# A change to a kernel

A Trainium2 kernel in raw Bass. Each change is traced through the code before it is run; then its result is given, and at the end why.

## The inputs

From the reference program:

~~~python
kernel_name = 'mk_vit_tower_d1_tok_img768_r4_dde462'
~~~

The reference program's inputs, by name, type and shape:

~~~text
x: float32 [2, 3, 64, 64]
L0_tok_ln_gamma: float32 [144]
L0_tok_ln_beta: float32 [144]
L0_tok_W: float32 [144, 192]
L0_tok_b: float32 [192]
L0_attn_W_attn: float32 [192, 576]
L0_attn_b_attn: float32 [576]
L0_attn_W_proj: float32 [192, 192]
L0_attn_b_proj: float32 [192]
L0_ffn_router_w: float32 [192, 4]
L0_ffn_router_b: float32 [4]
L0_ffn_w1: float32 [4, 192, 192]
L0_ffn_b1: float32 [4, 192]
L0_ffn_w2: float32 [4, 192, 192]
L0_ffn_b2: float32 [4, 192]
~~~

## The kernel

This version passes the check below. Parts that the changes do not touch are left out, as marked.

~~~python
import concourse.bass as bass
from concourse import mybir
from contextlib import ExitStack
def vit_tower(nc, x, tok_gamma, tok_beta, tok_w, tok_b, w_attn, b_attn, w_proj, b_proj,
              router_w, router_b, w1, b1, w2, b2, out):
    fp32 = mybir.dt.float32
    fp32r = mybir.dt.float32r
    bf16 = mybir.dt.bfloat16
    ALU = mybir.AluOpType
    ACT = mybir.ActivationFunctionType
    AX = mybir.AxisListType
    P = 128
    B, C, IMG, _ = x.shape
# ... lines 14 to 17 left out
    KINDS = 3
    FK = ROWS * PATCH
    F = KINDS * FK
    FB = F - P
    D = tok_w.shape[1]
    DB = D - P
    S = G * G
    TPB = S // P
    NT = B * TPB
    TOK = B * S
    H = 12
    HS = D // H
    HG = 4
    NG = H // HG
    UNITS = B * NG
    PAIRS = H // 2
    SLOT = 4 * HS
    NE, HID = router_w.shape[1], w1.shape[2]
    NH = NE * HID
# ... lines 37 to 39 left out
    SCALE = float(HS) ** -0.5
    MASKED = -1e30
    START = 36
    FILL = {("tok_t", 1): 2, ("tok", 1): 13, ("x2_t", 1): 2}
    STEADY = {("qkv", 3): (("pv", 0), 4)}
    BEFORE = {("qkv", 2): 3}
    OFF = float(2 ** 30)
    ctx = ExitStack()
    with ctx:
        def sb(name, shape, dt=fp32):
            return ctx.enter_context(nc.sbuf_tensor(name, shape, dt))
        def sem(name):
            return ctx.enter_context(nc.semaphore(name))
        img = sb("img", [B * G, ROWS, IMG])
        img_up = sb("img_up", [B * G, ROWS, IMG])
        first_up = img_up[0:B, :, :].rearrange("i (c r) w -> i c r w", c=C)
        patches = sb("patches", [B * G, G, F])
        tokens = sb("tokens", [P, NT, F])
# ... lines 58 to 61 left out
        qkvw = sb("qkvw", [P, 3, 3 * D])
        qkvw_hi = sb("qkvw_hi", [P, 3, 3 * D], fp32r)
        qkvw_lo = sb("qkvw_lo", [P, 2, 3 * D], fp32r)
        rw = sb("rw", [P, 3, NE])
        rw_hi = sb("rw_hi", [P, 3, NE], fp32r)
        rw_lo = sb("rw_lo", [P, 2, NE], fp32r)
        w1_sb = sb("w1_sb", [P, 3, NH])
        w1_hi = sb("w1_hi", [P, 3, NH], fp32r)
        w1_lo = sb("w1_lo", [P, 2, NH], fp32r)
# ... lines 71 to 74 left out
        r_bias = sb("r_bias", [2, NE], fp32r)
        projw = sb("projw", [P, NG, TPB, D])
        projb = sb("projb", [P, D])
        w2_sb = sb("w2_sb", [P, HC, D])
        b2_sb = sb("b2_sb", [NE, D])
        b2_hi = sb("b2_hi", [NE, D], fp32r)
        b2_lo = sb("b2_lo", [NE, D], fp32r)
# ... lines 82 to 85 left out
        expert_rows = sb("expert_rows", [NE + 2, NH])
        hid_rows = sb("hid_rows", [NE + 2, NH], fp32r)
        ones_r = sb("ones_r", [2, P], fp32r)
        ones = sb("ones", [P, TPB + 1, HS])
# ... lines 90 to 92 left out
        first_wins = sb("first_wins", [P, TPB, NE])
        stats = sb("stats", [P, NT, 6])
        mv = sb("mv", [P, NT, 2])
        var_eps = sb("var_eps", [P, NT])
        rstd = sb("rstd", [P, NT])
        xn = sb("xn", [P, NT, D])
        xs = sb("xs", [P, NT, 2, D], fp32r)
# ... lines 100 to 102 left out
        h = sb("h", [P, NT, D])
        halves = sb("halves", [P, 2, 2 * H, 4, HS], fp32r)
        qk_t = sb("qk_t", [P, NG, 4, TOK], fp32r)
        v_aug = sb("v_aug", [P, NT, 2 * H + 1, HS])
        neg_max = sb("neg_max", [P, 2, TPB, HG])
        max_parts = sb("max_parts", [P, 2, TPB, 2, 2, SLOT], fp32r)
        probs = sb("probs", [P, 2, HG * (S + P)])
        recip = sb("recip", [P, 2, P])
        ctx_t = sb("ctx_t", [P, B, NG, P])
        best = sb("best", [P, NT])
        tie = sb("tie", [P, NT, NE])
        onehot = sb("onehot", [P, NT, NE])
        onehot_t = sb("onehot_t", [NE, TOK], fp32r)
        others_t = sb("others_t", [NE + 2, TOK], fp32r)
        hidden = sb("hidden", [P, B, HC, S])
        skip = sb("skip", [P, NT, D])
        result = sb("result", [P, NT, D])
# ... lines 120 to 130 stand in the diff
            "more 2, mask 3, mask 4, more 3, mask 5, y 2, y 3").split(","))]
        BIG_STAGES = ("qkv", "turn", "scores", "expo", "x3_t", "hidden")
        SMALL_STAGES = ("tok_t", "tok", "x2_t", "max_t", "pv", "proj", "route", "onehot_t", "y")
        BIG = [use for use in ORDER if use[0] in BIG_STAGES]
        def small_bank(use):
            if use[0] in ("tok_t", "tok", "x2_t", "y"):
                return use[1] % 2
            return int(use[0] == "pv" and use[1] not in (NG, UNITS - 1) or
                       use in (("max_t", UNITS - 1), ("route", 0), ("onehot_t", 0)))
# ... lines 140 to 142 left out
            n = BIG.index(what)
            return n % 2, n // 2
        def small_use(what):
            w = 0 if what in SMALL[0] else 1
            return w, SMALL[w].index(what)
        img_in, up_in, zero_in = sem("img_in"), sem("up_in"), sem("zero_in")
        first_in = sem("first_in")
        pad_done = sem("pad_done")
        patches_done = sem("patches_done")
# ... lines 152 to 158 stand in the diff
        ones_set = sem("ones_set")
        ftb_full, ftb_done = sem("ftb_full"), sem("ftb_done")
        stats_done, aggr_done = sem("stats_done"), sem("aggr_done")
        dve_step = sem("dve_step")
        pool_step = sem("pool_step")
        var_done = sem("var_done")
        rstd_done = sem("rstd_done")
        xn_done = sem("xn_done")
        ft_done, x2t_done, x3t_done = sem("ft_done"), sem("x2t_done"), sem("x3t_done")
        hi_done, lo_done = sem("hi_done"), sem("lo_done")
        turn_full = sem("turn_full")
        turned = [sem(f"turned{g}") for g in range(NG)]
        max_split = sem("max_split")
        maxt_done = sem("maxt_done")
        slots_set = sem("slots_set")
        exp_done = sem("exp_done")
        causal_done = sem("causal_done")
        pv_out = sem("pv_out")
# ... lines 177 to 183 stand in the diff
        hid_set = sem("hid_set")
        bias_zero, bias_hi, hid_b1 = sem("bias_zero"), sem("bias_hi"), sem("hid_b1")
        xhi_done, xlo_done = sem("xhi_done"), sem("xlo_done")
        even_scores, even_shifted = sem("even_scores"), sem("even_shifted")
        onehot_done, onehott_done = sem("onehot_done"), sem("onehott_done")
        hidden_done = sem("hidden_done")
        skip_done = sem("skip_done")
        result_done = sem("result_done")
# ... lines 192 to 194 left out
        h_in, h_out, logit_in, max_done = sem("h_in"), sem("h_out"), sem("logit_in"), sem("max_done")
        warm_set, recip_done, proj_zero = sem("warm_set"), sem("recip_done"), sem("proj_zero")
        block = ctx.enter_context(nc.Block())
        def cols(t):
            return slice(P * t, P * t + P)
        def regroup(queue, t):
            i0 = B * (G // TPB) * (t % TPB) + t // TPB
            queue.dma_start(tokens[:, t, :],
                            patches[i0:i0 + B * (G // TPB) - 1:B, :, :]).then_inc(tokens_in[t], 16)
        def load_chunks(queue, dst, rows, done, blocks=1):
            for c, p0, r0, r1 in ((0, 0, 0, P), (1, 0, P, D), (1, DB, 0, DB), (2, 0, DB, D)):
                d = dst[p0:p0 + r1 - r0, c, :]
                if blocks > 1:
                    d = d.rearrange("d (e n) -> d e n", e=blocks)
                queue.dma_start(d, rows(slice(r0, r1))).then_inc(done, 16)
        @block.sync
        def _(sp):
            x_rows = x.rearrange("b c (i r) w -> b i c (r w)", r=PATCH)
            for b in range(B):
                sp.dma_start(img[b:B * G:B, :, :].rearrange("i (c r) w -> i c (r w)", c=C),
                             x_rows[b]).then_inc(img_in, 16)
            sp.dma_start(first_up[:, :, SHIFT:PATCH, :], x[:, :, 0:SHIFT, :]).then_inc(first_in, 16)
            planes = tok_w.rearrange("(q c) n -> c q n", c=F // 16)
            sp.dma_start(tokw_a[:], planes[0:P // 16]).then_inc(tokw_in, 16)
            sp.dma_start(tokw_b[0:FB, :], planes[P // 16:]).then_inc(tokw_in, 16)
            sp.wait_ge(patches_done, 4)
            for t in (0, 2):
# ... lines 222 to 227 stand in the diff
                             bias_parts[:, i, 0:NB1].bitcast(fp32)).then_inc(bias_rows, 16)
                sp.dma_start(r_bias[i:i + 1, :].bitcast(fp32),
# ... lines 230 to 240 stand in the diff
                for i in range(TPB):
                    p0 = HS * (TPB * j + i)
                    sp.dma_start(projw[p0:p0 + HS, :, i, :], heads[j]).then_inc(projw_in, 16)
            sp.wait_ge(hid_set, 1)
            for i in range(2):
                sp.dma_start(hid_rows[NE + i:NE + i + 1, :].bitcast(fp32),
                             bias_parts[:, i, NB1:NB1 + NB2].bitcast(fp32)).then_inc(hid_b1, 16)
            for t in range(NT):
                sp.wait_ge(result_done, t + 1)
                sp.dma_start(out[t // TPB, cols(t % TPB), :], result[:, t, :]).then_inc(out_done, 16)
            sp.wait_ge(out_done, 16 * NT)
        @block.gpsimd
        def _(pool):
            step = [0]
            def link(ins):
                step[0] += 1
                ins.then_inc(pool_step, 1)
                pool.wait_ge(pool_step, step[0])
            link(nc.gpsimd.memset(ident[:], 0.0))
            link(nc.gpsimd.affine_select(out=ident[:], in_=ident[:], compare_op=ALU.not_equal, fill=1.0,
                                         base=0, pattern=[[-1, P]], channel_multiplier=1))
            nc.gpsimd.tensor_copy(ident_b[:], ident[:]).then_inc(idents, 1)
            link(nc.gpsimd.memset(minus_half[:], -0.5))
            link(nc.gpsimd.memset(later[:], 0.0))
            nc.gpsimd.affine_select(out=later[:], in_=later[:], compare_op=ALU.is_ge, fill=MASKED,
# ... lines 266 to 271 stand in the diff
                pool.dma_start(bias_in[:, 0:NB1], b_attn.rearrange("(p c) -> p c", c=NB1)).then_inc(bias_loaded, 16)
                pool.dma_start(bias_in[:, NB1:NB1 + NB2],
                               b1.rearrange("e n -> (e n)").rearrange("(p c) -> p c", c=NB2)).then_inc(bias_loaded, 16)
                pool.dma_start(bias_in[0:NE, NB1 + NB2:], router_b.rearrange("(p c) -> p c", c=1))\
# ... lines 276 to 281 stand in the diff
                pool.wait_ge(var_done, n_rstd[0])
                s = slice(TPB * b, TPB * b + TPB)
                nc.gpsimd.tensor_tensor(rstd[:, s], var_eps[:, s], minus_half[:], ALU.pow).then_inc(rstd_done, 1)
            def causal(u):
                pool.wait_ge(exp_done, u + 1)
                on = probs[:, u % 2, 0:HG * S].rearrange("p (g q) -> p g q", g=HG)[:, :, 0:P]
                off = probs[:, u % 2, HG * S:].rearrange("p (g q) -> p g q", g=HG)
                for blk in (on, off):
                    nc.gpsimd.affine_select(out=blk, in_=blk, compare_op=ALU.is_ge, fill=0.0, base=0,
                                            pattern=[[0, HG], [1, P]], channel_multiplier=-1)\
                        .then_inc(causal_done, 1)
            def skips(b):
                pool.wait_ge(xn_done, 2 * NT + TPB * b + TPB)
# ... lines 295 to 342 stand in the diff
        @block.scalar
        def _(act):
            def affine_in(n, vec):
                planes = vec.rearrange("(q c a) -> c q a", c=F // 16, a=1)
                with nc.allow_non_contiguous_dma(reason="a small vector"):
                    act.dma_start(gb_a[:, n:n + 1], planes[0:P // 16]).then_inc(gb_in, 16)
                    act.dma_start(gb_b[0:FB, n:n + 1], planes[P // 16:]).then_inc(gb_in, 16)
            for b in range(B):
                rows = x[b, :, SHIFT:IMG - SHIFT, :].rearrange("c (i r) w -> i c (r w)", r=PATCH)
                act.dma_start(img_up[B + b:B * G:B, :, :].rearrange("i (c r) w -> i c (r w)", c=C),
# ... lines 353 to 359 left out
            def small_in(what):
                w, n = small_use(what)
                act.wait_ge(small_full[w], n + 1)
                return w
            def tok_turned(t):
                w = small_in(("tok_t", t))
                nc.scalar.activation(ft_a[:, cols(t)], small[w][:, 0:P], ACT.Identity, bias=gb_a[:, 1:2],
                                     scale=gb_a[:, 0:1]).then_inc(ft_done, 1)
            def turned_copy(t):
                w = small_in(("x2_t", t))
                nc.scalar.activation(xt[:, :, cols(t)], small[w][:, 0:3 * P].rearrange("p (c q) -> p c q", c=3),
                                     ACT.Copy).then_inc(x2t_done, 1)
            def x_high(n):
                for t in range(TPB * (n % B), TPB * (n % B) + TPB):
                    act.wait_ge(xn_done, NT * (1 + n // B) + t + 1)
                    nc.scalar.activation(xs[:, t, 0, :], xn[:, t, :], ACT.Copy).then_inc(xhi_done, 1)
            def split_high(t):
                a, n = big_use(("qkv", t))
                act.wait_ge(qk_full, t + 1)
                if t >= 2:
                    a2, n2 = big_use(("turn", t - 2))
                    act.wait_ge(big_full[a2], n2 + 1)
                q = big[a][:, 0:D].rearrange("p (n d) -> p n d", n=H)
                k = big[a][:, D:2 * D].rearrange("p (n d) -> p n d", n=H)
                nc.scalar.activation(halves[:, t % 2, 0:H, 1:3, :], q.unsqueeze(2).to_broadcast([P, H, 2, HS]),
                                     ACT.Copy).then_inc(hi_done, 1)
                nc.scalar.activation(halves[:, t % 2, H:2 * H, 1:4:2, :],
                                     k.unsqueeze(2).to_broadcast([P, H, 2, HS]), ACT.Copy).then_inc(hi_done, 1)
            def values_in(t):
                a, n = big_use(("qkv", t))
                act.wait_ge(big_full[a], n + 1)
                v = big[a][:, 512:512 + D].rearrange("p (n d) -> p n d", n=H)
                nc.scalar.activation(v_aug[:, t, 1:2 * H:2, :], v, ACT.Copy).then_inc(v_done, 1)
            def turned_halves(t):
                a, m = big_use(("turn", t))
                for g in (0, 2):
# ... lines 396 to 399 left out
                    nc.scalar.activation(qk_t[:, g, :, cols(t)],
                                         big[a][:, 512 * g:512 * g + 512].rearrange("p (n q) -> p n q", n=4),
                                         ACT.Copy).then_inc(turned[g], 1)
            def max_rows(u):
                w = small_in(("max_t", u))
                b, g = u // NG, u % NG
                for r0 in (0, SLOT):
                    nc.scalar.activation(qk_t[r0:r0 + 2, g, 0:2, S * b:S * b + S],
                                         small[w][r0:r0 + 2, :].rearrange("p (n q) -> p n q", n=2),
                                         ACT.Copy).then_inc(maxt_done, 1)
            def exps(u):
                a, n = big_use(("expo", u))
                act.wait_ge(big_full[a], n + 1)
                if u >= 2:
                    w, m = small_use(("pv", u - 2))
                    act.wait_ge(small_full[w], m + 1)
                nc.scalar.activation(probs[:, u % 2, :], big[a][:, :], ACT.Exp, scale=SCALE).then_inc(exp_done, 1)
            def gelu(n):
                b, c = n // (HC // 2), n % (HC // 2) * 2
                a, _ = big_use(("hidden", b))
# ... lines 420 to 423 left out
            def qkvw_high(c):
                nc.scalar.activation(qkvw_hi[:, c, :], qkvw[:, c, :], ACT.Copy).then_inc(qkvw_hi_done, 1)
            act.wait_ge(gb_in, 16 * 4)
            act.wait_ge(ones_set, 2)
            for stage, n in ORDER:
                if stage == "tok_t":
                    tok_turned(n)
                if (stage, n) == ("tok_t", 1):
# ... lines 432 to 450 stand in the diff
                if stage == "x2_t":
                    turned_copy(n)
                if stage == "qkv":
                    split_high(n)
                if stage == "v":
                    values_in(n)
                if stage == "turn":
                    turned_halves(n)
                if stage == "max_t":
                    max_rows(n)
                if stage == "expo":
                    exps(n)
                if stage == "x3_t":
                    a, m = big_use(("x3_t", n))
                    act.wait_ge(big_full[a], m + 1)
                    for i in range(TPB):
                        nc.scalar.activation(xt[:, :, cols(TPB * n + i)],
                                             big[a][:, 512 * i:512 * i + 3 * P].rearrange("p (c q) -> p c q", c=3),
                                             ACT.Copy).then_inc(x3t_done, 1)
# ... lines 470 to 472 left out
        def _(dve):
            step = [0]
            def link(ins):
                step[0] += 1
                ins.then_inc(dve_step, 1)
                dve.wait_ge(dve_step, step[0])
            def small_in(what):
                w, n = small_use(what)
                dve.wait_ge(small_full[w], n + 1)
                return w
            def big_in(what):
                a, n = big_use(what)
                dve.wait_ge(big_full[a], n + 1)
                return a
            nc.vector.memset(warm[:], 0.0).then_inc(warm_set, 1)
            nc.vector.memset(first_up[:, :, 0:SHIFT, :], 0.0).then_inc(zero_in, 1)
            nc.vector.memset(patches[:, 0, 2 * FK:3 * FK], 0.0).then_inc(pad_done, 1)
# ... lines 490 to 495 stand in the diff
            nc.vector.tensor_copy(patch_view(0), img[:].rearrange("p r (j c) -> p j r c", c=PATCH))\
                .then_inc(patches_done, 1)
            nc.vector.tensor_copy(
                patch_view(2, 1),
                img[:, :, SHIFT:IMG - SHIFT].rearrange("p r (j c) -> p j r c", c=PATCH)).then_inc(patches_done, 1)
            dve.wait_ge(pad_done, 1)
            nc.vector.tensor_copy(patch_view(2)[:, 0, :, SHIFT:PATCH], img[:, :, 0:SHIFT]).then_inc(patches_done, 1)
            dve.wait_ge(up_in, 16 * B)
# ... lines 504 to 506 left out
                .then_inc(patches_done, 1)
            n_rstd = [0]
            stats_of = [0]
            def variances(b, eps):
                ts = range(TPB * b, TPB * b + TPB)
                stats_of[0] += TPB
                dve.wait_ge(stats_done, stats_of[0])
                for t in ts:
                    nc.vector.bn_aggr(mv[:, t, :], stats[:, t, :]).then_inc(aggr_done, 1)
# ... lines 516 to 526 stand in the diff
                dve.wait_ge(hi_done, 2 * t + 2)
                q = big[a][:, 0:D].rearrange("p (n d) -> p n d", n=H)
                k = big[a][:, D:2 * D].rearrange("p (n d) -> p n d", n=H)
                for x_, rows, hi, lo in ((q, slice(0, H), 1, 3), (k, slice(H, 2 * H), 1, 2)):
                    nc.vector.tensor_tensor(halves[:, t % 2, rows, lo, :], x_, halves[:, t % 2, rows, hi, :].bitcast(fp32),
                                            ALU.subtract).then_inc(lo_done, 1)
            def turned_halves(t):
                a, _ = big_use(("turn", t))
                dve.wait_ge(turn_full, 2 * t + 2)
                nc.vector.tensor_copy(qk_t[:, 1, :, cols(t)],
                                      big[a][:, 512:2 * 512].rearrange("p (n q) -> p n q", n=4)).then_inc(turned[1], 1)
            def maxima(u):
                a = big_in(("scores", u))
                if u >= 2:
                    w, n = small_use(("max_t", u - 2))
# ... lines 542 to 551 left out
                high, low = (max_parts[:, p, :, :, :, c].rearrange("p i n o -> p i o n") for c in range(2))
                link(nc.vector.tensor_copy(high, whole))
                nc.vector.tensor_tensor(low, whole, high.bitcast(fp32), ALU.subtract).then_inc(max_split, 1)
            def context(u):
                w = small_in(("pv", u))
                nc.vector.reciprocal(recip[:, u % 2, :], small[w][:, P:2 * P]).then_inc(recip_done, 1)
                dve.wait_ge(recip_done, u + 1)
                nc.vector.tensor_tensor(ctx_t[:, u // NG, u % NG, :], small[w][:, 0:P], recip[:, u % 2, :],
                                        ALU.mult).then_inc(pv_out, 1)
            def attention_out(b):
                w = small_in(("proj", b))
                dve.wait_ge(h_biased, b + 1)
                s = slice(TPB * b, TPB * b + TPB)
                nc.vector.tensor_tensor(h[:, s, :], small[w][:, 0:TPB * D].rearrange("p (t d) -> p t d", t=TPB),
                                        h[:, s, :], ALU.add).then_inc(h_out, 1)
# ... lines 567 to 569 left out
            def route(b):
                w = small_in(("route", b))
                s = slice(TPB * b, TPB * b + TPB)
                logit = small[w][:, 0:TPB * NE].rearrange("p (t e) -> p t e", t=TPB)
                top = best[:, s].unsqueeze(2).to_broadcast([P, TPB, NE])
                link(nc.vector.tensor_reduce(best[:, s], logit, AX.X, ALU.max))
                nc.vector.tensor_tensor(tie[:, s, :], logit, top, ALU.is_equal).then_inc(logit_in, 1)
                dve.wait_ge(logit_in, b + 1)
                link(nc.vector.tensor_tensor(tie[:, s, :], tie[:, s, :], first_wins[:], ALU.mult))
                link(nc.vector.tensor_reduce(best[:, s], tie[:, s, :], AX.X, ALU.max))
                nc.vector.tensor_tensor(onehot[:, s, :], tie[:, s, :], top, ALU.is_equal)\
                    .then_inc(onehot_done, 1)
            def onehot_rows(b):
                w = small_in(("onehot_t", b))
                s = slice(S * b, S * b + S)
                dve.wait_ge(others_set, 1)
                nc.vector.tensor_scalar(others_t[0:NE, s], small[w][0:NE, 0:S], 1.0, None,
                                        ALU.subtract).then_inc(onehott_done, 1)
                nc.vector.tensor_copy(onehot_t[:, s], small[w][0:NE, 0:S]).then_inc(onehott_done, 1)
            def last_sum(t):
                w = small_in(("y", t))
                dve.wait_ge(skip_done, t // TPB + 1)
                nc.vector.tensor_tensor(result[:, t, :], small[w][:, 0:D], skip[:, t, :],
                                        ALU.add).then_inc(result_done, 1)
            nc.vector.memset(v_aug[:, :, 0:2 * H + 1:2, :], 0.0).then_inc(ones_set, 1)
# ... lines 595 to 597 left out
            nc.vector.tensor_tensor(bias_parts[:, 1, :], bias_in[:], bias_parts[:, 0, :].bitcast(fp32),
                                    ALU.subtract).then_inc(bias_split, 1)
            nc.vector.memset(ones_r[:].bitcast(fp32), 1.0).then_inc(ones_set, 1)
            def tok_turned(t):
                dve.wait_ge(gb_in, 16 * 4)
                dve.wait_ge(ones_set, 1)
                dve.wait_ge(ftb_full, t + 1)
                nc.vector.tensor_scalar(ft_b[0:FB, cols(t)], big[1][0:FB, 512 * (t % 2):512 * (t % 2) + P],
                                        gb_b[:, 0:1], gb_b[:, 1:2], ALU.mult, ALU.add).then_inc(ftb_done, 1)
            for b in range(B):
                for t in (TPB * b, TPB * b + 1):
                    dve.wait_ge(tokens_in[t], 16)
# ... lines 610 to 616 stand in the diff
                    nc.vector.bn_stats(stats[:, n, :], small[w][:, 0:D]).then_inc(stats_done, 1)
                if stage == "proj":
                    attention_out(n)
# ... lines 620 to 641 stand in the diff
                        nc.vector.tensor_tensor(xs[:, t, 1, :], xn[:, t, :], xs[:, t, 0, :].bitcast(fp32),
# ... lines 643 to 650 stand in the diff
                    nc.vector.tensor_copy(hid_rows[:], expert_rows[:]).then_inc(hid_set, 1)
                if stage == "low":
                    split_low(n)
                if stage == "turn":
                    turned_halves(n)
                if stage == "scores":
                    if n == 0:
                        dve.wait_ge(consts, 4)
                    maxima(n)
                if stage == "pv":
# ... lines 661 to 668 left out
        def _(pe):
            def read_by(what):
                stage, n = what
                return {
                    "tok_t": (ft_done, n + 1), "tok": (h_in, n + 1), "x2_t": (x2t_done, n + 1),
                    "qkv": (lo_done, 2 * n + 2), "turn": (turned[0], n + 1),
                    "scores": (max_done, 2 * n + 2), "max_t": (maxt_done, 2 * n + 2),
                    "expo": (exp_done, n + 1), "pv": (pv_out, n + 1),
# ... lines 677 to 681 left out
            def ready(what):
                w, n = small_use(what)
# ... lines 684 to 686 left out
            def big_ready(what):
                a, n = big_use(what)
                if n:
                    last = BIG[2 * (n - 1) + a]
                    pe.wait_ge(*read_by(last))
                    if last[0] == "qkv":
                        pe.wait_ge(v_done, last[1] + 1)
                    if last[0] == "turn":
# ... lines 695 to 699 left out
            def turn_tokens(t):
                w = ready(("tok_t", t))
                nc.tensor.transpose(small[w][:, 0:P], xn[:, t, 0:P], ident[:]).then_inc(small_full[w], 1)
                if t >= 2:
                    pe.wait_ge(ftb_done, t - 1)
                nc.tensor.transpose(big[1][0:FB, 512 * (t % 2):512 * (t % 2) + P], xn[:, t, P:F], ident[:])\
# ... lines 706 to 713 left out
                return [(k, w[:, k, c0:c1]) for k, w in ((0, w_hi), (1, w_hi), (2, w_hi), (0, w_lo), (1, w_lo))]
            def rows_out(what, xa, xb, wa, wb, width):
                w = ready(what)
                t = what[1]
                mm(small[w][:, 0:width], xa[:, cols(t)], wa, stop=False)
                mm(small[w][:, 0:width], xb[:, cols(t)], wb, start=False).then_inc(small_full[w], 1)
            def qkv(t, o, c0, c1):
                a, _ = big_use(("qkv", t))
# ... lines 722 to 729 stand in the diff
                a = big_ready(("turn", t))
                pe.wait_ge(lo_done, 2 * t + 2)
                pe.wait_ge(hi_done, 2 * t + 2)
                pe.wait_ge(slots_set, 3)
                for g in range(NG):
                    for i in range(4):
                        n = PAIRS * (i // 2) + 2 * g + i % 2
                        last = nc.tensor.transpose(
                            big[a][:, 512 * g + P * i:512 * g + P * i + P].bitcast(fp32r),
                            halves[:, t % 2, 2 * n:2 * n + 2, :, :].rearrange("p n s d -> p (n s d)"), ident_r[:])
# ... lines 740 to 745 left out
            def scores(u):
                a = big_ready(("scores", u))
# ... lines 748 to 751 left out
                for area, width, q0 in areas:
                    mm(area[:, :, width - P:width], ident_b[:],
                       later[:].unsqueeze(1).to_broadcast([P, 512 // width, P]), skip_group_check=True)
                pe.wait_ge(turned[g], TPB * (b + 1))
                for n, odd, j in ((2, 0, 0), (2, 0, 1), (1, 1, 0), (0, 0, 0), (1, 1, 1), (0, 0, 1), (2, 1, 0), (2, 1, 1)):
                    area, width, q0 = areas[n]
# ... lines 758 to 760 left out
                    last = mm(area[:, (2 * odd if n == 2 else 0) + j, :], qk(hd, 0, b, q0, q0 + P),
                              qk(hd, 1, b, 0, width), start=False, skip_group_check=True)
# ... lines 763 to 765 left out
            def max_rows(u):
                w = ready(("max_t", u))
                pe.wait_ge(max_split, u + 1)
                for i in range(TPB):
                    for n in range(2):
                        c = S * n + P * i
                        last = nc.tensor.transpose(
                            small[w][0:SLOT + 2, c:c + P].bitcast(fp32r),
                            max_parts[:, u % 2, i, n, :, :].rearrange("p o s -> p (o s)")[:, 0:SLOT + 2], ident_r[:])
                last.then_inc(small_full[w], 1)
            def shifted_scores(u):
                a = big_ready(("expo", u))
# ... lines 778 to 791 left out
            def values(u):
                w = ready(("pv", u))
                b, g = u // NG, u % NG
                for of_ones in (0, 1):
                    for k, i in ((0, 0), (0, 1), (1, 1)):
                        if not of_ones:
                            pe.wait_ge(causal_done, 2 * u + k + 1)
                        for j in range(HG):
# ... lines 800 to 803 left out
                            last = mm(small[w][32 * j:32 * j + 32, P * of_ones:P * of_ones + P],
# ... lines 805 to 807 left out
            def project(b):
                w = ready(("proj", b))
                pe.wait_ge(pv_out, NG * (b + 1))
                for g in range(NG):
                    last = mm(small[w][:, 0:TPB * D], ctx_t[:, b, g, :],
                              projw[:, g, :, :].rearrange("p i n -> p (i n)"), start=(g == 0), stop=(g == NG - 1))
                last.then_inc(small_full[w], 1)
            def hidden_in(b, chunks):
                a, _ = big_use(("hidden", b))
                s = slice(S * b, S * b + S)
                for c in chunks:
                    o = big[a][:, S * c:S * c + S]
                    for n, (k, w) in enumerate(products(P * c, P * c + P, w1_hi, w1_lo)):
                        mm(o, w, xt[:, k, s], start=(c % 2 == 0 and n == 0), skip_group_check=True)
            def mask_experts(n):
                b, c0 = n // (HC // 2), n % (HC // 2) * 2
                a, _ = big_use(("hidden", b))
                pe.wait_ge(onehott_done, 2 * b + 1)
                s = slice(S * b, S * b + S)
# ... lines 827 to 830 left out
            def experts_out(t):
# ... lines 832 to 834 left out
                mm(small[w][:, 0:D], onehot_t[:, cols(t)], b2_hi[:], stop=False)
                mm(small[w][:, 0:D], onehot_t[:, cols(t)], b2_lo[:], start=False, stop=False)
                for c in range(HC):
                    if c % 2 == 0:
                        pe.wait_ge(hidden_done, (HC * b + c) // 2 + 1)
                    last = mm(small[w][:, 0:D], hidden[:, b, c, cols(t % TPB)], w2_sb[:, c, :],
# ... lines 841 to 849 left out
            for stage, n in ORDER:
                if (stage, n) in STEADY:
                    use, count = STEADY[stage, n]
                    w = ready(use)
                    for i in range(count):
                        mm(small[w][:, :], warm[:, 0:P], warm[:])
                if stage == "tok_t":
                    pe.wait_ge(xn_done, n + 1)
                    turn_tokens(n)
                if stage == "tok":
# ... lines 860 to 862 left out
                    rows_out(("tok", n), ft_a, ft_b, tokw_a[:], tokw_b[:], D)
                if stage == "x2_t":
                    w = ready(("x2_t", n))
                    pe.wait_ge(xlo_done, n + 1)
                    turn_rows(small[w], n).then_inc(small_full[w], 1)
                if stage == "qkv":
                    pe.wait_ge(qkvw_hi_done, 3)
                    pe.wait_ge(bias_rows, 16 * 4)
                    big_ready(("qkv", n))
                    if n == 1:
                        pe.wait_ge(ftb_done, NT)
                    keep_warm(BEFORE.get((stage, n), 0))
                    pe.wait_ge(x2t_done, n + 1)
                    qkv(n, 0, 0, 2 * D).then_inc(qk_full, 1)
                if stage == "v":
                    a, _ = big_use(("qkv", n))
                    qkv(n, 512, 2 * D, 3 * D).then_inc(big_full[a], 1)
                if stage == "turn":
                    turn_halves(n)
                if stage == "scores":
                    pe.wait_ge(consts, 4)
                    pe.wait_ge(ones_set, 3)
                    scores(n)
                if stage == "max_t":
                    max_rows(n)
                if stage == "expo":
                    shifted_scores(n)
                if stage == "pv":
                    values(n)
                if stage == "proj":
                    pe.wait_ge(projw_in, 16 * TPB * HG)
                    project(n)
                if stage == "x3_t":
                    a = big_ready(("x3_t", n))
                    pe.wait_ge(xlo_done, NT + TPB * (n + 1))
                    turn_rows(big[a], TPB * n)
# ... lines 899 to 905 stand in the diff
                        mm(o, ones_r[:], r_bias[:], stop=False)
                        for j, (k, rws) in enumerate(products(0, NE, rw_hi, rw_lo)):
                            last = mm(o, xt[:, k, cols(TPB * n + i)], rws, start=False, stop=(j == 4))
                    last.then_inc(small_full[w], 1)
                if stage == "onehot_t":
                    w = ready(("onehot_t", n))
                    pe.wait_ge(onehot_done, n + 1)
                    for i in range(TPB):
                        last = nc.tensor.transpose(small[w][0:NE, P * i:P * i + P], onehot[:, TPB * n + i, :],
                                                   ident[:])
                    last.then_inc(small_full[w], 1)
                if stage == "hidden":
                    pe.wait_ge(weights_hi, 5)
                    pe.wait_ge(weights_lo, 5)
                    big_ready(("hidden", n))
                    pe.wait_ge(x3t_done, 2 * n + 2)
                    hidden_in(n, (0, 1))
                if stage == "more":
                    c = 2 + 2 * (n % 2)
                    hidden_in(n // 2, (c, c + 1))
                if stage == "mask":
# ... lines 927 to 933 stand in the diff
_INS = ['x', 'L0_tok_ln_gamma', 'L0_tok_ln_beta', 'L0_tok_W', 'L0_tok_b', 'L0_attn_W_attn', 'L0_attn_b_attn',
        'L0_attn_W_proj', 'L0_attn_b_proj', 'L0_ffn_router_w', 'L0_ffn_router_b', 'L0_ffn_w1', 'L0_ffn_b1',
        'L0_ffn_w2', 'L0_ffn_b2']
def kernel(**inputs):
    import numpy as _np
    import concourse.bacc as _bacc
    from concourse import mybir as _mybir
    from concourse.bass_utils import run_bass_kernel_spmd as _run
# ... lines 942 to 951 left out
~~~

## The check

Each version is built for the chip and then run in the instruction-level simulator with its race detector on. The run must end, and the outputs must be finite and agree with the reference within bounds. A version can fail by a data race, a semaphore race, a deadlock, NaN or inf, wrong values, a read of memory that it has not written, or a refusal by the build. The simulator fills memory that was never written with NaN and refuses most reads of bytes that still belong to an earlier tile.

## Change 1, to the kernel above

~~~diff
--- before.py
+++ after.py
@@ -120,11 +120,11 @@
         big = [ctx.enter_context(nc.psum_tensor(f"big{i}", [P, 3 * 512], fp32)) for i in range(2)]
         small = [ctx.enter_context(nc.psum_tensor(f"small{i}", [P, 512], fp32)) for i in range(2)]
         ORDER = [(stage, int(n)) for stage, n in (use.split() for use in (
-            "tok_t 0, tok_t 1, tok 0, tok 1, split 0, x2_t 0, x2_t 1, tok_t 2, tok_t 3,"
-            "qkv 0, qkv 1, low 0, tok 2, tok 3, v 0, low 1, v 1, xn 1, turn 0, turn 1, split 1,"
+            "tok_t 0, tok_t 1, tok 0, tok 1, split 0, x2_t 0, x2_t 1, tok_t 2, tok_t 3, high 0, weights 0,"
+            "qkv 0, qkv 1, high 1, low 0, tok 2, tok 3, v 0, low 1, weights 1, v 1, xn 1, turn 0, turn 1, split 1,"
             "scores 0, x2_t 2, x2_t 3, qkv 2, low 2, v 2, max_t 0, scores 1, expo 0, qkv 3, low 3, v 3,"
-            "max_t 1, turn 2, scores 2, turn 3, pv 0, max_t 2, expo 1, weights 0,"
-            "scores 3, expo 2, pv 1, max_t 3, weights 1, scores 4, expo 3, pv 2, max_t 4, weights 2,"
+            "max_t 1, turn 2, scores 2, turn 3, pv 0, max_t 2, expo 1,"
+            "scores 3, expo 2, pv 1, max_t 3, scores 4, expo 3, pv 2, max_t 4, high 2,"
             "scores 5, expo 4, proj 0, max_t 5, norm 0, pv 3, split 2, expo 5, pv 4, x3_t 0, pv 5,"
             "route 0, hidden 0, onehot_t 0, proj 1, more 0, mask 0, mask 1, more 1, mask 2,"
             "norm 1, split 3, y 0, x3_t 1, y 1, route 1, hidden 1, onehot_t 1,"
@@ -152,7 +152,7 @@
         tokens_in = [sem(f"tokens_in{t}") for t in range(NT)]
         tokw_in, qkvw_in, projw_in, rw_in = sem("tokw_in"), sem("qkvw_in"), sem("projw_in"), sem("rw_in")
         projb_in, h_biased = sem("projb_in"), sem("h_biased")
-        w1_in, w2_in = sem("w1_in"), sem("w2_in")
+        w1_in, w2_in, b2_in = sem("w1_in"), sem("w2_in"), sem("b2_in")
         gb_in = sem("gb_in")
         consts = sem("consts")
         idents = sem("idents")
@@ -177,7 +177,7 @@
         qk_full = sem("qk_full")
         hidden_full = sem("hidden_full")
         v_done = sem("v_done")
-        others_set, qkvw_lo_rest = sem("others_set"), sem("qkvw_lo_rest")
+        others_set = sem("others_set")
         qkvw_hi_done, qkvw_lo_done = sem("qkvw_hi_done"), sem("qkvw_lo_done")
         weights_hi, weights_lo = sem("weights_hi"), sem("weights_lo")
         bias_loaded, bias_split, bias_rows = sem("bias_loaded"), sem("bias_split"), sem("bias_rows")
@@ -222,6 +222,8 @@
                 regroup(sp, t)
             sp.dma_start(tokw_b[FB:FB + 1, :], tok_b.rearrange("(a n) -> a n", a=1)).then_inc(tokw_in, 16)
             load_chunks(sp, qkvw, lambda r: w_attn[r], qkvw_in)
+            w1_v = w1.rearrange("e d n -> d e n")
+            load_chunks(sp, w1_sb, lambda r: w1_v[r], w1_in, NE)
             sp.wait_ge(bias_split, 1)
             for i in range(2):
                 sp.dma_start(qkv_bias[i:i + 1, :].bitcast(fp32),
@@ -230,11 +232,9 @@
                              bias_parts[0:NE, i, NB1 + NB2:].bitcast(fp32)).then_inc(bias_rows, 16)
             sp.dma_start(projb[:], b_proj.rearrange("(a n) -> a n", a=1).to_broadcast([P, D])).then_inc(projb_in, 16)
             load_chunks(sp, rw, lambda r: router_w[r], rw_in)
-            w1_v = w1.rearrange("e d n -> d e n")
-            load_chunks(sp, w1_sb, lambda r: w1_v[r], w1_in, NE)
+            sp.dma_start(b2_sb[:], b2).then_inc(b2_in, 16)
             sp.dma_start(w2_sb[:], w2.rearrange("e n d -> (e n) d").rearrange("(c p) d -> p c d", p=P))\
                 .then_inc(w2_in, 16)
-            sp.dma_start(b2_sb[:], b2).then_inc(w2_in, 16)
             sp.wait_ge(proj_zero, 1)
             heads = w_proj.rearrange("(g j d) n -> j d g n", g=NG, j=HG)
             for j in range(HG):
@@ -266,6 +266,8 @@
                                     base=0, pattern=[[-1, P]], channel_multiplier=1).then_inc(consts, 1)
             link(nc.gpsimd.memset(ones[:], 0.0))
             nc.gpsimd.memset(ones[:, 1, :], 1.0).then_inc(consts, 1)
+            for e in range(NE):
+                link(nc.gpsimd.memset(first_wins[:, :, e:e + 1], float(NE - e)))
             nc.gpsimd.memset(bias_in[:], 0.0).then_inc(bias_zero, 1)
             pool.wait_ge(bias_zero, 1)
             with nc.allow_non_contiguous_dma(reason="small vectors"):
@@ -276,6 +278,11 @@
                     .then_inc(bias_loaded, 16)
             pool.wait_ge(patches_done, 4)
             regroup(pool, 3)
+            nc.gpsimd.memset(max_parts[:].bitcast(fp32), 0.0).then_inc(consts, 1)
+            link(nc.gpsimd.memset(expert_rows[:], 0.0))
+            ev = expert_rows[:].rearrange("e (f n) -> e f n", f=NE)
+            nc.gpsimd.affine_select(out=ev, in_=ev, compare_op=ALU.not_equal, fill=OFF, base=0,
+                                    pattern=[[-1, NE], [0, HID]], channel_multiplier=1).then_inc(consts, 1)
             n_rstd = [0]
             def rstds(b):
                 n_rstd[0] += 1
@@ -295,48 +302,29 @@
                 s = slice(TPB * b, TPB * b + TPB)
                 nc.gpsimd.tensor_tensor(skip[:, s, :], h[:, s, :], xn[:, s, 0:D], ALU.add)\
                     .then_inc(skip_done, 1)
-            def low_halves(lo, w, hi, c):
-                return nc.gpsimd.tensor_tensor(lo[:, c, :], w[:, c, :], hi[:, c, :].bitcast(fp32), ALU.subtract)
+            def bias_added(b):
+                pool.wait_ge(projb_in, 16)
+                pool.wait_ge(xn_done, NT + TPB * b + TPB)
+                s = slice(TPB * b, TPB * b + TPB)
+                nc.gpsimd.tensor_tensor(h[:, s, :], h[:, s, :], projb[:].unsqueeze(1).to_broadcast([P, TPB, D]),
+                                        ALU.add).then_inc(h_biased, 1)
             rstds(0)
             rstds(1)
-            plain = halves[:].bitcast(fp32)
-            nc.gpsimd.memset(plain[:, :, 0:H, 0, :], 0.0).then_inc(slots_set, 1)
-            nc.gpsimd.memset(plain[:, :, H:2 * H, 0, 2:HS], 0.0).then_inc(slots_set, 1)
-            nc.gpsimd.memset(plain[:, :, H:2 * H, 0, 0:2], 1.0).then_inc(slots_set, 1)
             for stage, n in ORDER:
                 if stage == "expo":
                     causal(n)
                 if stage == "tok" and n % TPB == TPB - 1:
                     rstds(n // TPB)
-                    if n > TPB:
-                        nc.gpsimd.memset(projw[:], 0.0).then_inc(proj_zero, 1)
-                    if n < TPB:
-                        pool.wait_ge(qkvw_hi_done, 1)
-                        low_halves(qkvw_lo, qkvw, qkvw_hi, 0).then_inc(qkvw_lo_done, 1)
-                if stage == "qkv" and n == 0:
-                    nc.gpsimd.memset(max_parts[:].bitcast(fp32), 0.0).then_inc(consts, 1)
-                    link(nc.gpsimd.memset(expert_rows[:], 0.0))
-                    ev = expert_rows[:].rearrange("e (f n) -> e f n", f=NE)
-                    nc.gpsimd.affine_select(out=ev, in_=ev, compare_op=ALU.not_equal, fill=OFF, base=0,
-                                            pattern=[[-1, NE], [0, HID]], channel_multiplier=1).then_inc(consts, 1)
-                    for e in range(NE):
-                        link(nc.gpsimd.memset(first_wins[:, :, e:e + 1], float(NE - e)))
+                if (stage, n) == ("tok_t", 3):
+                    pool.wait_ge(x2t_done, TPB)
+                    plain = halves[:].bitcast(fp32)
+                    nc.gpsimd.memset(plain[:, :, 0:H, 0, :], 0.0).then_inc(slots_set, 1)
+                    nc.gpsimd.memset(plain[:, :, H:2 * H, 0, 2:HS], 0.0).then_inc(slots_set, 1)
+                    nc.gpsimd.memset(plain[:, :, H:2 * H, 0, 0:2], 1.0).then_inc(slots_set, 1)
+                    bias_added(0)
                 if (stage, n) == ("scores", 0):
-                    pool.wait_ge(projb_in, 16)
-                    for b in range(B):
-                        pool.wait_ge(xn_done, NT + TPB * b + TPB)
-                        s = slice(TPB * b, TPB * b + TPB)
-                        nc.gpsimd.tensor_tensor(h[:, s, :], h[:, s, :], projb[:].unsqueeze(1).to_broadcast([P, TPB, D]),
-                                                ALU.add).then_inc(h_biased, 1)
-                if (stage, n) == ("weights", 0):
-                    pool.wait_ge(weights_hi, 2)
-                    for c in range(2):
-                        low_halves(rw_lo, rw, rw_hi, c).then_inc(weights_lo, 1)
-                    nc.gpsimd.tensor_tensor(b2_lo[:], b2_sb[:], b2_hi[:].bitcast(fp32), ALU.subtract)\
-                        .then_inc(weights_lo, 1)
-                if stage == "weights" and n < 2:
-                    pool.wait_ge(weights_hi, 3 + n)
-                    low_halves(w1_lo, w1_sb, w1_hi, n).then_inc(weights_lo, 1)
+                    pool.wait_ge(xlo_done, NT)
+                    bias_added(1)
                 if stage == "proj":
                     rstds(n)
                     skips(n)
@@ -432,19 +420,19 @@
                     act.wait_ge(qkvw_in, 16 * 4)
                     qkvw_high(0)
                     qkvw_high(1)
-                if stage == "weights":
-                    if n == 0:
+                if stage == "high":
+                    act.wait_ge(w1_in, 16 * 4)
+                    nc.scalar.activation(w1_hi[:, n, :], w1_sb[:, n, :], ACT.Copy).then_inc(weights_hi, 1)
+                    if n == 1:
                         act.wait_ge(rw_in, 16 * 4)
                         nc.scalar.activation(rw_hi[:], rw[:], ACT.Copy).then_inc(weights_hi, 1)
-                        act.wait_ge(w2_in, 16 * 2)
+                        act.wait_ge(b2_in, 16)
                         nc.scalar.activation(b2_hi[:], b2_sb[:], ACT.Copy).then_inc(weights_hi, 1)
-                        act.wait_ge(w1_in, 16 * 4)
-                    nc.scalar.activation(w1_hi[:, n, :], w1_sb[:, n, :], ACT.Copy).then_inc(weights_hi, 1)
                 if stage == "split":
                     x_high(n)
                 if (stage, n) == ("split", 0):
                     qkvw_high(2)
-                if stage == "tok" and n >= TPB:
+                if stage == "tok":
                     w = small_in(("tok", n))
                     act.wait_ge(stats_done, NT + n + 1)
                     nc.scalar.activation(h[:, n, :], small[w][:, 0:D], ACT.Copy).then_inc(h_in, 1)
@@ -490,6 +478,7 @@
             nc.vector.memset(ft_b[:], 1.0).then_inc(ones_set, 1)
             dve.wait_ge(idents, 1)
             nc.vector.tensor_copy(ident_r[:], ident[:]).then_inc(idents, 1)
+            nc.vector.memset(projw[:], 0.0).then_inc(proj_zero, 1)
             def patch_view(k, j0=0):
                 return patches[:, j0:G, FK * k:FK * k + FK].rearrange("p j (r c) -> p j r c", c=PATCH)
             dve.wait_ge(img_in, 16 * B)
@@ -516,11 +505,20 @@
                 dve.wait_ge(aggr_done, stats_of[0])
                 nc.vector.tensor_scalar(var_eps[:, ts[0]:ts[-1] + 1], mv[:, ts[0]:ts[-1] + 1, 1], eps, None,
                                         ALU.add).then_inc(var_done, 1)
+            def token_rows(t):
+                return tokens[:, t, :]
+            def h_rows(t):
+                return h[:, t, :]
+            def tok_rows(t):
+                w, _ = small_use(("tok", t))
+                return small[w][:, 0:D]
+            def low_halves(lo, w, hi, c):
+                return nc.vector.tensor_tensor(lo[:, c, :], w[:, c, :], hi[:, c, :].bitcast(fp32), ALU.subtract)
             def normalise(src, b, width):
                 n_rstd[0] += 1
                 dve.wait_ge(rstd_done, n_rstd[0])
                 for t in range(TPB * b, TPB * b + TPB):
-                    nc.vector.tensor_scalar(xn[:, t, 0:width], src[:, t, :], mv[:, t, 0:1], rstd[:, t:t + 1],
+                    nc.vector.tensor_scalar(xn[:, t, 0:width], src(t), mv[:, t, 0:1], rstd[:, t:t + 1],
                                             ALU.subtract, ALU.mult).then_inc(xn_done, 1)
             def split_low(t):
                 a, _ = big_use(("qkv", t))
@@ -610,7 +608,7 @@
                     nc.vector.bn_stats(stats[:, t, :], tokens[:, t, :]).then_inc(stats_done, 1)
                 variances(b, TOK_EPS)
                 if b == 0:
-                    normalise(tokens, b, F)
+                    normalise(token_rows, b, F)
             for stage, n in ORDER:
                 if stage == "tok":
                     w = small_in(("tok", n))
@@ -620,22 +618,21 @@
                 if stage == "tok" and n % TPB == TPB - 1:
                     variances(n // TPB, EPS)
                     if n < TPB:
-                        for t in (n - 1, n):
-                            w, _ = small_use(("tok", t))
-                            nc.vector.tensor_copy(h[:, t, :], small[w][:, 0:D]).then_inc(h_in, 1)
+                        dve.wait_ge(qkvw_hi_done, 1)
+                        low_halves(qkvw_lo, qkvw, qkvw_hi, 0).then_inc(qkvw_lo_done, 1)
                         dve.wait_ge(h_in, n + 1)
-                        normalise(h, 0, D)
+                        normalise(tok_rows, 0, D)
                 if stage == "xn":
                     dve.wait_ge(h_in, TPB * (n + 1))
-                    normalise(h, n, D)
+                    normalise(h_rows, n, D)
                 if stage == "proj":
                     variances(n, EPS)
                 if stage == "tok_t":
                     tok_turned(n)
                 if (stage, n) == ("tok_t", 1):
-                    normalise(tokens, 1, F)
+                    normalise(token_rows, 1, F)
                 if stage == "norm":
-                    normalise(h, n, D)
+                    normalise(h_rows, n, D)
                 if stage == "split":
                     for t in range(TPB * (n % B), TPB * (n % B) + TPB):
                         dve.wait_ge(xhi_done, NT * (n // B) + t + 1)
@@ -643,8 +640,16 @@
                                                 ALU.subtract).then_inc(xlo_done, 1)
                     if n == 0:
                         dve.wait_ge(qkvw_hi_done, 2)
-                        nc.vector.tensor_tensor(qkvw_lo[:, 1, :], qkvw[:, 1, :], qkvw_hi[:, 1, :].bitcast(fp32),
-                                                ALU.subtract).then_inc(qkvw_lo_rest, 1)
+                        low_halves(qkvw_lo, qkvw, qkvw_hi, 1).then_inc(qkvw_lo_done, 1)
+                if stage == "weights":
+                    dve.wait_ge(weights_hi, n + 1)
+                    low_halves(w1_lo, w1_sb, w1_hi, n).then_inc(weights_lo, 1)
+                    if n == 1:
+                        dve.wait_ge(weights_hi, 4)
+                        for c in range(2):
+                            low_halves(rw_lo, rw, rw_hi, c).then_inc(weights_lo, 1)
+                        nc.vector.tensor_tensor(b2_lo[:], b2_sb[:], b2_hi[:].bitcast(fp32), ALU.subtract)\
+                            .then_inc(weights_lo, 1)
                 if (stage, n) == ("expo", UNITS - 1):
                     nc.vector.memset(others_t[:].bitcast(fp32), 1.0).then_inc(others_set, 1)
                     dve.wait_ge(consts, 4)
@@ -722,8 +727,7 @@
                 mm(big[a][:, o:o + c1 - c0], ones_r[:], qkv_bias[:, c0:c1], stop=False)
                 for n, (k, w) in enumerate(products(c0, c1, qkvw_hi, qkvw_lo)):
                     if t == 0 and n == 3:
-                        pe.wait_ge(qkvw_lo_done, 1)
-                        pe.wait_ge(qkvw_lo_rest, 1)
+                        pe.wait_ge(qkvw_lo_done, 2)
                     last = mm(big[a][:, o:o + c1 - c0], xt[:, k, cols(t)], w, start=False, stop=(n == 4))
                 return last
             def turn_halves(t):
@@ -899,7 +903,7 @@
                     turn_rows(big[a][:, 512:], TPB * n + 1).then_inc(big_full[a], 1)
                 if stage == "route":
                     w = ready(("route", n))
-                    pe.wait_ge(weights_lo, 2)
+                    pe.wait_ge(weights_lo, 4)
                     pe.wait_ge(x3t_done, 2 * n + 2)
                     for i in range(TPB):
                         o = small[w][:, NE * i:NE * i + NE]
@@ -927,7 +931,7 @@
                     pe.wait_ge(hid_b1, 16 * 2)
                     mask_experts(n)
                 if stage == "y":
-                    pe.wait_ge(w2_in, 16 * 2)
+                    pe.wait_ge(w2_in, 16)
                     pe.wait_ge(weights_lo, 5)
                     experts_out(n)
                 keep_warm(FILL.get((stage, n), 0))
~~~

### Trace

1. Hunks in order.
 - ORDER: high 0 and weights 0 go before qkv 0, high 1 after qkv 1, weights 1 after low 1, high 2 after max_t 4. The old weights 0 to 2 go.
 - Semaphores: b2_in is added and qkvw_lo_rest removed.
 - SP: the w1 load moves before the bias_split wait, and b2_sb goes before w2_sb on b2_in.
 - Pool setup: first_wins, max_parts and expert_rows are set before the loop.
 - Pool loop: halves memsets and bias_added(0) go to tok_t 3, bias_added(1) to scores 0. Low halves and the projw memset leave Pool.
 - ACT: stage high makes w1_hi, rw_hi and b2_hi. Stage tok copies small to h for every n.
 - DVE: projw memset, src as a function, tok_rows read from PSUM, low halves of qkvw, w1, rw and b2.
 - PE: waits become qkvw_lo_done 2, weights_lo 4 at route, w2_in 16.

2. Does ORDER still parse, and do banks move? Each string piece but the last ends in a comma, so `split(",")` gives clean pairs. BIG filters on BIG_STAGES; high and weights are in neither list, and neither small-bank stage order nor big order changes. Sizes here: D=192, S=256, TPB=2, B=2, NT=4, NG=3, UNITS=6.

3. weights_hi, all on ACT: high 0 gives 1 (w1_hi plane 0); high 1 gives 2 (plane 1), 3 (rw_hi), 4 (b2_hi); high 2 gives 5 (plane 2). DVE weights 0 waits 1 and reads plane 0; weights 1 waits 2 for plane 1, then 4 for rw_hi and b2_hi. PE hidden waits 5. Each threshold names the right producer.

4. weights_lo, all on DVE: 1 is w1_lo[0], 2 is w1_lo[1], 3 and 4 are rw_lo[0] and [1], 5 is b2_lo. Route needs rw_lo, so 4 is right; rw_hi comes with it, since rw_lo followed the wait for 4 on weights_hi. Hidden waits 5, y waits 5. Both w1_lo and rw_lo have two planes and n and c stay below 2.

5. qkvw_lo_done: DVE at tok 1 waits `qkvw_hi_done, 1` and gives 1 for plane 0; at split 0 it waits 2 and gives 2 for plane 1. PE waits 2. ACT made planes 0 and 1 at tok_t 1, before tok 0, so DVE's wait is met.

6. DMA counts. w1_in has four DMAs, total 64, and ACT waits 64. rw_in is 64. b2_in has one DMA and a wait for 16. w2_in now has one DMA, and y waits 16. Every wait is the full total, so partial counts cannot satisfy it.

7. Can ACT hang at high 1? It needs rw and b2, which SP issues after `sp.wait_ge(bias_split, 1)`. bias_split is incremented by DVE before its ORDER loop, fed by Pool's bias DMAs, which precede `pool.wait_ge(patches_done, 4)`. SP's later waits (proj_zero, hid_set) come after b2. No cycle through ACT.

8. DVE weights 0 sits after tok_t 3 and waits on ACT high 0. ACT up to there needs PE x2_t 0 and 1, tok_t 2 and 3; PE needs xlo_done 2 and ftb_done 1 and 2, all issued by DVE earlier. For weights 1, ACT's high 1 comes after split_high(0) and (1), before tok 2; split_high needs qk_full 1 and 2, whose low-plane wait is met by step 5. PE qkv 1 waits ftb_done 4, issued by DVE at tok_t 3 before weights 0. Progress holds.

9. ACT tok 0: `act.wait_ge(stats_done, NT + n + 1)` is 5, and 6 for tok 1. Four increments come from the token rows, then tok 0's bn_stats gives 5 and tok 1's gives 6. ACT therefore reads small[0] only after DVE's stats read finished, and small[1] likewise. bn_stats of tok 1 is on small[1] while ACT reads small[0]: different banks. DVE waits `h_in, n + 1` = 2 after issuing both stats, so no cycle.

10. The new PSUM read: normalise(tok_rows, 0, D) reads small[0] and small[1] after h_in reaches 2. PE frees a tok bank on `"tok": (h_in, n + 1)`, which is now reached before this read. Can PE overwrite? The next user of small[0] is x2_t 0, which also has `pe.wait_ge(xlo_done, n + 1)`. xlo_done 1 follows xhi_done 1, which followed ACT's wait for xn_done 4+0+1 = 5, the completion of normalise t=0. For x2_t 1 on small[1], xlo_done 2 follows xhi_done 2 and xn_done 6, normalise t=1. Both overwrites are ordered.

11. Between them PE runs keep_warm(13) after tok 1. Its body is left out, so its bank is not shown; it takes only a count and is also called in stage qkv after big_ready. The diff does not touch it, and the printed lines give no collision. ACT's own reads of both banks ended by h_in 2, and its next small access is x2_t. The read has a single PSUM tensor input with SBUF pointer scalars and SBUF output, legal for VectorE per the Trainium skill's PSUM page.

12. h for b=0: ACT writes h[:,0:2], then Pool bias_added(0) reads and writes it. Pool waits xn_done 4+2 = 6, reached after DVE's h_in 2 wait, so both copies landed. No one else reads h[0:2] before attention_out, which waits h_biased 1. For b=1, Pool waits xlo_done 4 and xn_done 8; the xn 1 stage read h[2:4] by then. h_biased 2 follows for proj 1.

13. Could Pool's earlier placement block? At tok_t 3 it waits x2t_done 2, projb_in 16 and xn_done 6; none of these needs Pool beyond its third rstds, done at tok 1. var_done 4 for tok 3 is consumed afterwards. slots_set reaches 3 before turn 0 needs it. The halves memsets touch slot 0 only; ACT writes 1:3 and 1:4:2, DVE writes slots 3 and 2. Disjoint.

14. consts: later 1, ones 2, max_parts 3, expert_rows 4; printed waits are for 4. The affine_select follows a linked memset. first_wins is linked and thus complete before consts 3, so DVE's consts 4 wait before scores 0 now covers route's read, as well as max_parts.

15. projw memset on DVE gives proj_zero 1; SP waits it before the head DMAs, and PE waits projw_in in full. The memset precedes every ORDER stage. Leftover names: qkvw_lo_rest and Pool's low_halves have no printed user, and DVE defines its own low_halves and the three row functions before use.

16. rw_lo, b2_lo and w1_lo values are still w minus the rounded high part with fp32r outputs, as low parts for the same products. xn for b=0 now comes from the PSUM value that h copies, so it is identical before the bias; stats were from PSUM too.

17. Weighing: counts, bank reuse and queue order all close. The riskiest access is DVE's read of small[0] and small[1] after h_in has already released them, closed by PE's `pe.wait_ge(xlo_done, n + 1)`; the remaining doubt is the unseen keep_warm bank. The forecast is a pass.

Verdict before the run: it passes the check (chance of passing: 88 in 100).

### Result

The version passed the check. It also gave the right result on a Trainium2 chip.

## Why change 1 passed

A near version failed with a data race:

~~~text
PsumBankConflict: PSUM bank conflict (core 0): DVE READ(small0) and the earlier Activation READ(small0) both use PSUM bank 6, partitions 0-31, and nothing orders them: the earlier instruction is Activation instruction #13 and engine DVE is only synchronized with Activation instructions through #11.
Prior Instruction I-210 : ACT Activation wait:S[stats_done]>=5 out=[dt.float32@h_set:[[768, 128], [1, 192]]] in=[dt.float32@small0_set:[[512, 128], [1, 192]], 0, 1, 0] func=ActivationFunctionType.Copy  update:S[h_in]++1
[cut]
~~~

From that version to this one:

~~~diff
--- before.py
+++ after.py
@@ -621,4 +621,5 @@
                         dve.wait_ge(qkvw_hi_done, 1)
                         low_halves(qkvw_lo, qkvw, qkvw_hi, 0).then_inc(qkvw_lo_done, 1)
+                        dve.wait_ge(h_in, n + 1)
                         normalise(tok_rows, 0, D)
                 if stage == "xn":
~~~

The easiest place to break is DVE's new read in `normalise(tok_rows, 0, D)`. It reads `small[w][:, 0:D]` in PSUM, while ACT now also copies both banks into `h` at stage `tok`. The rule, given by the PSUM skill page and the message, is that two engines must not access one bank and quadrant together, two reads included.

Besides the `small_full` wait in `small_in`, ACT's copy waits for `stats_done`: 5 for tok 0 and 6 for tok 1. The other waits ahead of DVE's read do not cover it. `rstd_done` comes from DVE's statistics through Pool. `qkvw_hi_done` at 1 comes from an ACT instruction issued before the copies, likely the #11 of the message.

`dve.wait_ge(h_in, n + 1)` with n = 1 waits for 2, which both ACT copies have then given. The near version lacked that line. Its message names exactly this pair: the DVE read of small0 against ACT I-210, which waits `stats_done` >= 5 and updates `h_in`.

In the kernel before this change, DVE made the b = 0 copies itself and normalised from `h`, so ACT did not read the banks there.

PE's overwrite is held off by `pe.wait_ge(xlo_done, n + 1)`, since xlo_done follows xhi_done and xn_done 5 and 6.

The trace in hindsight. The forecast was right. Steps 9 to 11 decided it: DVE waits for `h_in` at 2, and step 11 says ACT's "own reads of both banks ended by h_in 2", which is the pair in the near message. The recount agrees: `stats_done` 5 and 6, `xn_done` 5 and 6. Step 17 ranked the PE overwrite as the riskiest access, yet the near run shows that the ACT and DVE reads were the closer danger; the trace gave that only a clause. Step 11 rested on the left-out body of `keep_warm`; the pass in the simulator and the right result on the chip leave no sign of a collision there, though its bank is still not printed.

To carry over. When an engine's source moves from an SBUF copy to the PSUM bank that another engine is copying out, check for a wait that covers that copy's completion before the new read, even though both only read.
